# A change to a kernel

A Trainium2 kernel in Tile for eight cores. Each change is traced through the code before it is run; then its result is given, and at the end why.

## The inputs

From the reference program:

~~~python
kernel_name = 'mk_macaron_d1_jaxref_r8_b718cc'
~~~

The reference program's inputs, by name, type and shape, before any split over the cores:

~~~text
L0_attn_x: bfloat16 [8, 256, 128]
L0_attn_W_q: bfloat16 [128, 128]
L0_attn_W_k: bfloat16 [128, 128]
L0_attn_W_v: bfloat16 [128, 128]
L0_attn_W_o: bfloat16 [128, 128]
L0_ffn_gate_w: bfloat16 [8, 128]
L0_ffn_shared_gate: bfloat16 [256, 128]
L0_ffn_shared_up: bfloat16 [256, 128]
L0_ffn_shared_down: bfloat16 [128, 256]
L0_ffn_r_gate: bfloat16 [8, 256, 128]
L0_ffn_r_up: bfloat16 [8, 256, 128]
L0_ffn_r_down: bfloat16 [8, 128, 256]
~~~

## The kernel

This version passes the check below.

~~~python
import math
import numpy as np
import concourse.bass as bass
from concourse import mybir
A = mybir.AluOpType
F = mybir.ActivationFunctionType
X = mybir.AxisListType.X
BF = mybir.dt.bfloat16
F16 = mybir.dt.float16
F32 = mybir.dt.float32
U32 = mybir.dt.uint32
H = 128
NE = 8
EPS = 1e-5
SAFE = (70.0 * 8.0**0.5) ** 2
GROUPS = [list(range(8))]
ET = mybir.EngineType
def input_shard_spec():
    return {"L0_attn_x": (("core_a", "core_b", "hbm"), None, None)}
def _tables():
    import ml_dtypes
    d = np.arange(H) % 8
    freq = np.exp(-math.log(10000.0) * (2.0 * (d // 2)) / 8.0)
    col = np.arange(256)
    pos = 2 * (col % 128) + col // 128
    ang = freq[:, None] * pos[None, :]
    c = np.cos(ang)
    s = np.sin(ang) * np.where(d % 2 == 0, -1.0, 1.0)[:, None]
    sc = 8.0**-0.25
    cs = np.stack([c * sc, c * sc, s * sc, s * sc], axis=1).reshape(H, 4 * 256)
    i = np.arange(H)
    ident = np.eye(H)
    swap = np.eye(H)[i ^ 1]
    block = (i[:, None] // 8 == i[None, :] // 8).astype(np.float64)
    idt = np.concatenate([ident, swap, block], axis=1)
    jm = np.zeros((H, 4))
    for j in range(4):
        jm[:, j] = (np.arange(H) % 32) // 8 == j
    cols = np.concatenate([np.arange(H)[:, None], np.zeros((H, 1)), jm, np.full((H, 2), -0.5)], axis=1)
    idt = np.concatenate([idt, cols], axis=1)
    return idt.astype(ml_dtypes.bfloat16), cs.astype(ml_dtypes.bfloat16)
class Ctx:
    pass
def kernel(tc, ins, outs):
    nc = tc.nc
    V, S, P, T = nc.vector, nc.scalar, nc.gpsimd, nc.tensor
    out = outs[0]
    id_np, cs_np = _tables()
    id_d = nc.inline_tensor(id_np, name="mk_const_id")
    cb_d = nc.inline_tensor(cs_np, name="mk_const_cs")
    with tc.sbuf_pool(name="w", bufs=1) as wp:
        k = Ctx()
        def wt(name, shape, dt=BF):
            return wp.tile(shape, dt, name=name)
        k.x = wt("x", [128, 2, H])
        idt = wt("idt", [128, 392])
        cb = wt("cb", [128, 1024])
        cf = wt("cf", [128, 8], F32)
        gw = wt("gw", [8, H])
        sgn = wt("sgn", [128, 2, 128])
        sun = wt("sun", [128, 2, 128])
        sdn = wt("sdn", [128, 256])
        wn = wt("wn", [128, 4, 128])
        sgT = wt("sgT", [128, 1, 256])
        suT = wt("suT", [128, 1, 256])
        sdT = wt("sdT", [128, 2, 128])
        rgT = wt("rgT", [128, 1, 2048])
        ruT = wt("ruT", [128, 1, 2048])
        rdT = wt("rdT", [128, 2, 1024])
        wT = wt("wT", [128, 4, 128])
        xin = ins["L0_attn_x"][:, :, :].rearrange("b t h -> (b t) h")
        nc.sync.dma_start(out=k.x[:], in_=xin.rearrange("(p j) h -> p j h", j=2))
        def tr(t, ap):
            nc.sync.dma_start_transpose(out=t[:], in_=ap)
        nc.scalar.dma_start(out=idt[:], in_=id_d[:, :])
        P.dma_start(out=gw[:], in_=ins["L0_ffn_gate_w"][:, :])
        tr(ruT, ins["L0_ffn_r_up"][:, :, :].rearrange("e f h -> (e f) h"))
        nc.sync.dma_start(out=sgn[:], in_=ins["L0_ffn_shared_gate"][:, :].rearrange("(f p) h -> p f h", p=128))
        nc.sync.dma_start(out=sun[:], in_=ins["L0_ffn_shared_up"][:, :].rearrange("(f p) h -> p f h", p=128))
        nc.sync.dma_start(out=sdn[:], in_=ins["L0_ffn_shared_down"][:, :])
        tr(rgT, ins["L0_ffn_r_gate"][:, :, :].rearrange("e f h -> (e f) h"))
        tr(rdT, ins["L0_ffn_r_down"][:, :, :].rearrange("e h f -> (e h) f"))
        for i, w in enumerate("qkvo"):
            nc.sync.dma_start(out=wn[:, i], in_=ins["L0_attn_W_" + w][:, :])
        nc.sync.dma_start(out=cb[:], in_=cb_d[:, :])
        ident = idt[:, 0:128]
        swap = idt[:, 128:256]
        block = idt[:, 256:384]
        ctab = cb[:, 0:512].rearrange("p (a t) -> p a t", a=2)
        stab = cb[:, 512:1024].rearrange("p (a t) -> p a t", a=2)
        iotap = cf[:, 0:1]
        jmask = cf[:, 2:6]
        mh = wt("mh", [128, 2], F32)
        V.memset(mh[:], -0.5)
        mhalf = mh[:]
        wqT, wkT, wvT, woT = (wT[:, i] for i in range(4))
        junk = wt("junk", [128, 512])
        V.memset(junk[:], 0.0)
        preload = wt("preload", [128, 1], F32)
        S.activation(preload[:], junk[:, 0:1], F.Silu)
        ones = wt("ones", [128, 128])
        V.memset(ones[:], 1.0)
        vaug = wt("vaug", [128, 2, 16, 9])
        V.memset(vaug[:], 1.0)
        iota = wt("iota", [128, 1024], F16)
        P.iota(iota[:], pattern=[[1, 1024]], base=0, channel_multiplier=0, allow_small_or_imprecise_dtypes=True)
        gwT = wt("gwT", [128, 8])
        nsg = wt("nsg", [128, 8], F32)
        gwc = wt("gwc", [8, 128], F32)
        gws = wt("gws", [8, 1], F32)
        gwn = wt("gwn", [8, 2, 128])
        gwT2 = wt("gwT2", [128, 2, 8])
        wog = wt("wog", [128, 2, 8])
        wsw = wt("wsw", [128, 2, 128])
        m8b = wt("m8b", [128, 2, 8], F32)
        lgs = wt("lgs", [128, 2, 8], F32)
        ixb_ = wt("ixb_", [128, 2, 8], U32)
        def warm(dst, n, rhs=None):
            for _ in range(n):
                T.matmul(
                    dst, lhsT=junk[:, 0:128], rhs=junk[:] if rhs is None else rhs,
                    start=True, stop=True, skip_group_check=True,
                )
        def stats(sp, xt, n):
            st = sp.tile([128, 2, 6], F32, name=f"st{n}")
            mv = sp.tile([128, 2, 2], F32, name=f"mv{n}")
            rs = sp.tile([128, 2], F32, name=f"rs{n}")
            nmr = sp.tile([128, 2], F32, name=f"nmr{n}")
            ve = sp.tile([128, 2], F32, name=f"ve{n}")
            for j in range(2):
                V.bn_stats(st[:, j], xt[:, j])
            for j in range(2):
                V.bn_aggr(mv[:, j], st[:, j])
            V.tensor_scalar(ve[:], mv[:, :, 1], EPS, None, A.add)
            P.tensor_tensor(rs[:], ve[:], mhalf, A.pow)
            return mv, rs, nmr
        def normed(sp, xt, mv, rs, nmr, n):
            y = sp.tile([128, 2, H], BF, name=f"y{n}")
            V.scalar_tensor_tensor(nmr[:], mv[:, :, 0], -1.0, rs[:], A.mult, A.mult)
            for j in range(2):
                S.activation(y[:, j], xt[:, j], F.Identity, bias=nmr[:, j : j + 1], scale=rs[:, j : j + 1])
            return y
        def pick(lg, m8, ix):
            for j in range(2):
                V.max(m8[:, j], lg[:, j])
            for j in range(2):
                V.max_index(ix[:, j], m8[:, j], lg[:, j])
        def ffn(xt, n, out_dt, lgin=None):
            first = n == 1
            with tc.sbuf_pool(name=f"f{n}", bufs=1) as sp, tc.psum_pool(name=f"fp{n}", bufs=1, reuse_waits="tile") as pp:
                def ps(name, tag, shape, dt=F32):
                    bufs = {"misc": 1, "gu": 6, "acc": 1}[tag]
                    return pp.tile(shape, dt, name=f"{name}{n}", tag=tag, bufs=bufs)
                def sb(name, shape, dt=BF):
                    return sp.tile(shape, dt, name=f"{name}{n}")
                acc = ps("acc", "acc", [128, 2, 256])
                accf = acc[:].rearrange("p j t -> p (j t)")
                if first:
                    m8, ix = sb("m8", [128, 2, 8], F32), sb("ix", [128, 2, 8], U32)
                    warm(accf, 5)
                    px = ps("px", "gu", [128, 2, 128], BF)
                    xT = sb("xT", [128, 2, 128])
                    for j in range(2):
                        T.transpose(px[:, j], xt[:, j], ident)
                    S.copy(xT[:], px[:])
                    pg = ps("pg", "misc", [128, 8], BF)
                    T.transpose(pg[:], gw[:], ident[0:8, 0:8])
                    warm(accf, 1)
                else:
                    m8, ix = m8b, ixb_
                mv, rs, nmr = stats(sp, xt, n)
                if not first:
                    pick(lgin, m8, ix)
                if first:
                    V.tensor_copy(cf[:], idt[:, 384:392])
                    V.tensor_copy(gwT[:], pg[:])
                    center_gate()
                    lg = ps("lg", "gu", [128, 3, 8])
                    for j in range(2):
                        T.matmul(lg[:, j], lhsT=xT[:, j], rhs=gwT[:], start=True, stop=True)
                    T.matmul(lg[:, 2], lhsT=ones[:], rhs=gwT[:], start=True, stop=True)
                    L = sb("L", [128, 2, 8], F32)
                    V.tensor_scalar(nsg[:], lg[:, 2], -1.0, None, A.mult)
                    for j in range(2):
                        V.scalar_tensor_tensor(L[:, j], nsg[:], mv[:, j, 0:1], lg[:, j], A.mult, A.add)
                    pick(L, m8, ix)
                key = sb("key", [128, 2], F32)
                idf = sb("idf", [128, 2], F32)
                z = sb("z", [128, 2], F32)
                th = sb("th", [128, 2], F32)
                rss = sb("rss", [128, 2], F32)
                D = sb("D", [128, 2, 1024])
                def onehot(q, j):
                    c = slice(q * 512, q * 512 + 512)
                    eng = P if (q, j) == (1, 1) and not first else V
                    eng.tensor_scalar(D[:, j, c], iota[:, c], key[:, j : j + 1], None, A.is_equal)
                def gate_score():
                    V.tensor_tensor(z[:], m8[:, :, 0], rs[:], A.mult)
                    S.activation(th[:], z[:], F.Tanh, scale=0.5)
                    return normed(sp, xt, mv, rs, nmr, n)
                if first:
                    y = gate_score()
                V.tensor_scalar(key[:], ix[:, :, 0], 128.0, iotap, A.mult, A.add)
                V.tensor_copy(idf[:], ix[:, :, 0])
                onehot(0, 0)
                if not first:
                    y = gate_score()
                onehot(0, 1)
                onehot(1, 0)
                onehot(1, 1)
                V.scalar_tensor_tensor(rss[:], th[:], 1.0, rs[:], A.add, A.mult)
                ys = sb("ys", [128, 2, H])
                for j in range(2):
                    V.tensor_scalar(ys[:, j], xt[:, j], mv[:, j, 0:1], rss[:, j : j + 1], A.subtract, A.mult)
                if first:
                    warm(accf, 3)
                    p1 = ps("p1", "gu", [128, 7, 128], BF)
                    for f in range(2):
                        T.transpose(p1[:, f], sgn[:, f], ident)
                        T.transpose(p1[:, 2 + f], sun[:, f], ident)
                        T.transpose(p1[:, 4 + f], sdn[:, f * 128 : f * 128 + 128], ident)
                    S.copy(sgT[:, 0], p1[:, 0:2].rearrange("p a b -> p (a b)"))
                    S.copy(suT[:, 0], p1[:, 2:4].rearrange("p a b -> p (a b)"))
                    for i in range(2):
                        T.transpose(p1[:, 6, i * 8 : i * 8 + 8], gwn[:, i], ident[0:8, 0:8])
                    late["p1"] = p1
                warm(accf, 3, D[:, 1, 0:512])
                warm(accf, 2, D[:, 1, 512:1024])
                pT = ps("pT", "misc", [128, 2, 128], BF)
                yT = sb("yT", [128, 2, 128])
                for j in range(2):
                    T.transpose(pT[:, j], y[:, j], ident)
                S.copy(yT[:], pT[:])
                yTf = yT[:].rearrange("p j t -> p (j t)")
                xe = sb("gu", [128, NE, 2, 128])
                def gather(q):
                    for j in range(2):
                        pe = ps("pe", "gu", [128, 4, 128])
                        T.matmul(pe[:], lhsT=ys[:, j], rhs=D[:, j, q * 512 : q * 512 + 512], start=True, stop=True)
                        dst = xe[:, q * 4 : q * 4 + 4, j]
                        if j == 0:
                            S.activation(dst, pe[:], F.Copy, scale=0.5)
                        else:
                            V.tensor_scalar(dst, pe[:], 0.5, None, A.mult)
                dg = sb("dg", [128, 2, 128])
                for j in range(2):
                    V.tensor_scalar(dg[:, j], ident, idf[:, j : j + 1], None, A.mult)
                gather(0)
                gather(1)
                ixs = sb("ixs", [128, 256])
                M = sb("M", [128, NE, 256])
                ixb = ps("ixb", "misc", [128, 2, 128])
                for j in range(2):
                    T.matmul(ixb[:, j], lhsT=ones[:], rhs=dg[:, j], start=True, stop=True)
                S.copy(ixs[:], ixb[:].rearrange("p j t -> p (j t)"))
                pool_e = (6, 7)
                for e in range(NE):
                    eng = P if e in pool_e else V
                    eng.tensor_scalar(M[:, e], ixs[:], float(e), None, A.is_equal)
                gs = ps("gs", "gu", [128, 2, 256])
                us = ps("us", "gu", [128, 2, 256])
                for f in range(2):
                    T.matmul(gs[:, f], lhsT=sgT[:, 0, f * 128 : f * 128 + 128], rhs=yTf, start=True, stop=True)
                for f in range(2):
                    T.matmul(us[:, f], lhsT=suT[:, 0, f * 128 : f * 128 + 128], rhs=yTf, start=True, stop=True)
                ss = sb("ss", [128, 2, 256])
                us_ = sb("us_", [128, 2, 256])
                hs = sb("hs", [128, 2, 256])
                S.activation(ss[:], gs[:], F.Silu)
                S.copy(us_[:], us[:])
                P.tensor_tensor(hs[:], ss[:], us_[:], A.mult)
                def expand(w, f):
                    t = ps("r", "gu", [128, 256])
                    for e in range(NE):
                        c = e * 256 + f * 128
                        T.matmul(
                            t[:], lhsT=w[:, 0, c : c + 128], rhs=xe[:, e].rearrange("p j t -> p (j t)"),
                            start=(e == 0), stop=(e == NE - 1),
                        )
                    return t
                h = sb("h", [128, 2, 256])
                sg = sb("sg", [128, 2, 256])
                hm = sb("hm", [128, NE, 2, 256])
                def down(w, lh, last=False):
                    for j in range(2):
                        T.matmul(
                            acc[:, j, 0:128], lhsT=lh[:, j * 128 : j * 128 + 128], rhs=w,
                            start=down.first, stop=last, skip_group_check=True,
                        )
                        down.first = False
                down.first = True
                order = [0, 1, 6, 2, 3, 4, 7, 5]
                for f in range(2):
                    g = expand(rgT, f)
                    S.activation(sg[:, f], g[:], F.Silu)
                    if f == 0:
                        if first:
                            S.copy(sdT[:], late["p1"][:, 4:6])
                            S.copy(gwT2[:].rearrange("p a e -> p (a e)"), late["p1"][:, 6, 0:16])
                    u = expand(ruT, f)
                    if f == 1:
                        for e in order:
                            down(rdT[:, 0, e * 128 : e * 128 + 128], hm[:, e, 0])
                        for fs in range(2):
                            down(sdT[:, fs], hs[:, fs])
                    V.tensor_tensor(h[:, f], sg[:, f], u[:], A.mult)
                    for e in order:
                        eng = P if e in pool_e else V
                        eng.tensor_tensor(hm[:, e, f], h[:, f], M[:, e], A.mult)
                for e in order:
                    down(rdT[:, 1, e * 128 : e * 128 + 128], hm[:, e, 1], e == order[-1])
                if first:
                    prep_late(ps)
                xo = wt(f"xo{n}", [128, 2, H], out_dt)
                V.scalar_tensor_tensor(xo[:], acc[:, :, 0:128], 0.5, xt[:], A.mult, A.add)
            return xo
        late = {}
        def prep_late(ps):
            p2 = ps("p2", "gu", [128, 4, 128], BF)
            p3 = ps("p3", "gu", [128, 2, 128])
            for i in range(4):
                T.transpose(p2[:, i], wn[:, i], ident)
            for i in range(2):
                T.matmul(p3[:, i], lhsT=wn[:, i], rhs=swap, start=True, stop=True)
            S.activation(preload[:], ones[:, 0:1], F.Exp)
            S.copy(wT[:], p2[:])
            S.copy(wsw[:], p3[:])
        def center_gate():
            V.tensor_reduce(gws[:], gw[:], X, A.add)
            P.tensor_scalar(gws[:], gws[:], 1.0 / H, None, A.mult)
            P.tensor_tensor(gwc[:], gw[:], gws[:].broadcast_to([8, 128]), A.subtract)
            P.tensor_copy(gwn[:, 0], gwc[:])
            P.tensor_tensor(gwn[:, 1], gwc[:], gwn[:, 0], A.subtract)
        def attn(xt):
            n = 2
            with tc.sbuf_pool(name="at", bufs=1) as sp, tc.psum_pool(name="ap", bufs=1, reuse_waits="tile") as pp:
                def sb(name, shape, dt=BF):
                    return sp.tile(shape, dt, name=f"a_{name}")
                def ps(name, tag, shape, dt=F32):
                    return pp.tile(shape, dt, name=f"p_{name}", tag=tag, bufs={"s": 3, "m": 2}[tag])
                t1, t2, q, sq = (sb(nm, [128, 2, 256]) for nm in ("t1", "t2", "q", "sq"))
                km = sb("km", [128, 4, 256])
                E = sb("E", [128, 4, 4, 2, 256])
                a = sb("a", [128, 2, H])
                mv, rs, nmr = stats(sp, xt, n)
                pab = [ps(f"pab{i}", "s", [128, 2, 256]) for i in range(2)]
                junkp = ps("junk", "s", [128, 512])[:]
                pw = ps("wog", "m", [128, 8])
                pT = ps("yT", "m", [128, 2, 128], BF)
                yT = sb("yT", [128, 2, 128])
                y = sb("y", [128, 2, H])
                warm(junkp, 5)
                for i in range(2):
                    T.matmul(pw[:], lhsT=wn[:, 3], rhs=gwT2[:, i], start=(i == 0), stop=(i == 1))
                V.tensor_copy(wog[:, 0], pw[:])
                V.tensor_tensor(wog[:, 1], pw[:], wog[:, 0], A.subtract)
                for j in range(2):
                    V.tensor_scalar(y[:, j], xt[:, j], mv[:, j, 0:1], rs[:, j : j + 1], A.subtract, A.mult)
                warm(junkp, 5)
                for j in range(2):
                    T.transpose(pT[:, j], y[:, j], ident)
                V.tensor_copy(yT[:], pT[:])
                yTf = yT[:].rearrange("p j t -> p (j t)")
                for i, w in enumerate((wqT, wkT)):
                    T.matmul(pab[0][:, i], lhsT=w, rhs=yTf, start=True, stop=True)
                for i in range(2):
                    T.matmul(pab[1][:, i], lhsT=wsw[:, i], rhs=yTf, start=True, stop=True)
                pv = ps("pv", "m", [128, 2, 128])
                for j in range(2):
                    T.matmul(pv[:, j], lhsT=yT[:, j], rhs=wvT, start=True, stop=True)
                S.activation(sq[:], pab[0][:], F.Square)
                n2 = ps("n2", "m", [128, 2, 256])
                T.matmul(n2[:].rearrange("p a t -> p (a t)"), lhsT=block, rhs=sq[:].rearrange("p a t -> p (a t)"), start=True, stop=True)
                S.copy(vaug[:, :, :, 0:8], pv[:].rearrange("p j (h d) -> p j h d", d=8))
                V.tensor_tensor(t2[:], stab, pab[1][:], A.mult)
                V.tensor_tensor(t1[:], ctab, pab[0][:], A.mult)
                nm2 = sb("nm2", [128, 2], F32)
                safe = sb("safe", [128, 1], F32)
                safeb = sb("safeb", [128, 1])
                V.tensor_reduce(nm2[:], n2[:], X, A.max)
                V.tensor_tensor(q[:], t1[:], t2[:], A.add)
                V.tensor_scalar(safe[:], nm2[:, 0:1], nm2[:, 1:2], SAFE, A.mult, A.is_le)
                for j in range(4):
                    V.tensor_scalar(km[:, j], q[:, 1], jmask[:, j : j + 1], safe[:], A.mult, A.mult)
                V.tensor_copy(safeb[:], safe[:])
                o = ps("o", "m", [128, 2, 16, 9])
                begun = [True]
                def scores(j, gp):
                    st = ps("st", "s", [128, 2, 2, 256])
                    for i in range(2):
                        for gg in range(2):
                            r = 32 * (2 * gp + gg)
                            T.matmul(
                                st[:, gg, i], lhsT=km[r : r + 32, j, i * 128 : i * 128 + 128],
                                rhs=q[r : r + 32, 0], start=True, stop=True, tile_position=(r, 0),
                            )
                    if (j, gp) == (3, 1):
                        for gg in range(2):
                            S.activation(E[:, j, 2 * gp + gg], st[:, gg], F.Exp)
                    else:
                        S.activation(E[:, j, 2 * gp : 2 * gp + 2], st[:], F.Exp)
                def values(j, gp):
                    for gg in range(2):
                        g = 2 * gp + gg
                        for lt in range(2):
                            for i in range(2):
                                T.matmul(
                                    o[:, lt, 4 * g + j], lhsT=E[:, j, g, i, lt * 128 : lt * 128 + 128],
                                    rhs=vaug[:, i, 4 * g + j], start=begun[0], stop=(i == 1), skip_group_check=True,
                                )
                                begun[0] = False
                units = [(j, gp) for j in range(4) for gp in range(2)]
                for u in range(2):
                    scores(*units[u])
                hi = sb("xhi", [128, 2, 128])
                lo = sb("xlo", [128, 2, 128])
                xT = sb("xT", [128, 4, 128])
                flag = sb("flag", [1, 1], mybir.dt.int32)
                for u in range(8):
                    if u + 2 < 8:
                        scores(*units[u + 2])
                    if u == 0:
                        V.tensor_copy(hi[:], xt[:])
                        V.tensor_tensor(lo[:], xt[:], hi[:], A.subtract)
                    if u == 2:
                        pf = ps("flag", "m", [1, 1])
                        T.matmul(pf[:], lhsT=safeb[:], rhs=ones[:, 0:1], start=True, stop=True)
                        V.tensor_scalar(flag[:], pf[:], 128.0, None, A.subtract)
                    if u == 3:
                        px = ps("px", "m", [128, 4, 128], BF)
                        for j in range(2):
                            T.transpose(px[:, j], hi[:, j], ident)
                            T.transpose(px[:, 2 + j], lo[:, j], ident)
                        V.tensor_copy(xT[:], px[:])
                    values(*units[u])
                lg = ps("lg", "m", [128, 2, 8])
                lgf = [True]
                def lmm(j, lhsT, rhs, stop=False):
                    T.matmul(lg[:, j], lhsT=lhsT, rhs=rhs, start=lgf[0], stop=stop, skip_group_check=True)
                    lgf[0] = False
                for j in range(2):
                    lmm(j, xT[:, j], gwT2[:, 0])
                    lmm(j, xT[:, j], gwT2[:, 1])
                    lmm(j, xT[:, 2 + j], gwT2[:, 0])
                ri = sb("ri", [128, 2, 16], F32)
                V.reciprocal(ri[:], o[:, :, :, 8])
                V.tensor_tensor(
                    a[:].rearrange("p j (h d) -> p j h d", d=8), o[:, :, :, 0:8],
                    ri[:, :, :, None].broadcast_to([128, 2, 16, 8]), A.mult,
                )
                rv = nc.values_load(flag[:], min_val=-128, max_val=0)
                with tc.If(rv < 0):
                    exact(sb, ps, q, a)
                S.activation(preload[:], junk[:, 0:1], F.Silu)
                pT = ps("aT", "s", [128, 2, 128], BF)
                aT = sb("aT", [128, 2, 128])
                for j in range(2):
                    T.transpose(pT[:, j], a[:, j], ident)
                V.tensor_copy(aT[:], pT[:])
                po = ps("wo", "s", [128, 2, 128])
                for j in range(2):
                    T.matmul(po[:, j], lhsT=aT[:, j], rhs=woT, start=True, stop=True)
                for j in range(2):
                    lmm(j, aT[:, j], wog[:, 0])
                    lmm(j, aT[:, j], wog[:, 1], True)
                junkp = ps("warm", "s", [128, 2, 256])
                warm(junkp[:].rearrange("p a b -> p (a b)"), 6)
                xo = wt("x2", [128, 2, H], F32)
                V.tensor_tensor(xo[:], xt[:], po[:], A.add)
                S.copy(lgs[:], lg[:])
            return xo
        def exact(sb, ps, q, a):
            kh = sb("xkh", [128, 256])
            o = sb("xo", [128, 2, 16, 9], F32)
            nm = sb("xnm", [128, 1], F32)
            pr = sb("xpr", [128, 2, 128])
            prT = sb("xprT", [128, 2, 128])
            ri = sb("xri", [128, 2, 16], F32)
            with tc.For_i(0, 16) as hd:
                V.tensor_tensor(kh[:], q[:, 1], block[:, bass.ds(hd * 8, 1)].broadcast_to([128, 256]), A.mult)
                for lt in range(2):
                    st = ps("xst", "s", [128, 256])
                    T.matmul(st[:], lhsT=q[:, 0, lt * 128 : lt * 128 + 128], rhs=kh[:], start=True, stop=True)
                    V.tensor_reduce(nm[:], st[:], X, A.max, negate=True)
                    S.activation(pr[:], st[:].rearrange("p (i t) -> p i t", i=2), F.Exp, bias=nm[:])
                    pt = ps("xpt", "s", [128, 2, 128], BF)
                    for i in range(2):
                        T.transpose(pt[:, i], pr[:, i], ident)
                    V.tensor_copy(prT[:], pt[:])
                    po = ps("xpo", "s", [128, 9])
                    for i in range(2):
                        T.matmul(
                            po[:], lhsT=prT[:, i], rhs=vaug[:, i, bass.ds(hd, 1), :].rearrange("p a d -> p (a d)"),
                            start=(i == 0), stop=(i == 1),
                        )
                    V.tensor_copy(o[:, lt, bass.ds(hd, 1), :].rearrange("p a d -> p (a d)"), po[:])
            V.reciprocal(ri[:], o[:, :, :, 8])
            V.tensor_tensor(
                a[:].rearrange("p j (h d) -> p j h d", d=8), o[:, :, :, 0:8],
                ri[:, :, :, None].broadcast_to([128, 2, 16, 8]), A.mult,
            )
        with tc.manual_schedule(engines={ET.PE, ET.Activation, ET.DVE, ET.Pool}):
            x1 = ffn(k.x, 1, F32)
            x2 = attn(x1)
            x3 = ffn(x2, 3, BF, lgs)
            gate = P.nop()
        tc.hold_ready_signals(GROUPS, gate.ins)
        every = wt("every", [128, 8, 256])
        with tc.collective(replica_groups=GROUPS, shared_outs=[every[:]], sems=1) as cc:
            (recv,) = cc.sems
            cc.remote_dma_broadcast_einops(
                every[:], x3[:].rearrange("p j h -> p (j h)"), remote_sem=recv, repeat="R p f -> S p R f"
            )
            cc.wait_inc(recv, 16, acquire=[every[:]])
        nc.sync.dma_start(out=out[:, :, :].rearrange("r (p j) h -> p r (j h)", j=2), in_=every[:])
~~~

## The check

Each version is built for the chip and then run in the instruction-level simulator with its race detector on. The run must end, and the outputs must be finite and agree with the reference within bounds. A version can fail by a data race, a semaphore race, a deadlock, NaN or inf, wrong values, a read of memory that it has not written, or a refusal by the build. The simulator fills memory that was never written with NaN and refuses most reads of bytes that still belong to an earlier tile. Tile gives a tile its slot at its first write; tiles of one tag take their slots in the order in which the code first writes them, while other ready work may be reordered; a deadlock over slots is found when the kernel is built.

## Change 1, to the kernel above

~~~diff
--- before.py
+++ after.py
@@ -12,6 +12,8 @@
 H = 128
 NE = 8
 EPS = 1e-5
+CAP = 64
+NS = NE * CAP
 SAFE = (70.0 * 8.0**0.5) ** 2
 GROUPS = [list(range(8))]
 ET = mybir.EngineType
@@ -29,33 +31,34 @@
     sc = 8.0**-0.25
     cs = np.stack([c * sc, c * sc, s * sc, s * sc], axis=1).reshape(H, 4 * 256)
     i = np.arange(H)
-    ident = np.eye(H)
+    jm = np.stack([i % 32 // 8 == j for j in range(4)], axis=1)
+    slots = np.tile(CAP * np.arange(NE), (H, 2))
+    experts = np.tile(np.arange(NE), (H, 1))
+    id1 = np.concatenate([np.eye(H), jm, experts, slots], axis=1)
     swap = np.eye(H)[i ^ 1]
-    block = (i[:, None] // 8 == i[None, :] // 8).astype(np.float64)
-    idt = np.concatenate([ident, swap, block], axis=1)
-    jm = np.zeros((H, 4))
-    for j in range(4):
-        jm[:, j] = (np.arange(H) % 32) // 8 == j
-    cols = np.concatenate([np.arange(H)[:, None], np.zeros((H, 1)), jm, np.full((H, 2), -0.5)], axis=1)
-    idt = np.concatenate([idt, cols], axis=1)
-    return idt.astype(ml_dtypes.bfloat16), cs.astype(ml_dtypes.bfloat16)
+    block = i[:, None] // 8 == i[None, :] // 8
+    before = i[:, None] < i[None, :]
+    id2 = np.concatenate([before, block, swap], axis=1)
+    return [t.astype(ml_dtypes.bfloat16) for t in (id1, id2, cs)]
 class Ctx:
     pass
 def kernel(tc, ins, outs):
     nc = tc.nc
     V, S, P, T = nc.vector, nc.scalar, nc.gpsimd, nc.tensor
     out = outs[0]
-    id_np, cs_np = _tables()
-    id_d = nc.inline_tensor(id_np, name="mk_const_id")
+    id1_np, id2_np, cs_np = _tables()
+    id1_d = nc.inline_tensor(id1_np, name="mk_const_id1")
+    id2_d = nc.inline_tensor(id2_np, name="mk_const_id2")
     cb_d = nc.inline_tensor(cs_np, name="mk_const_cs")
     with tc.sbuf_pool(name="w", bufs=1) as wp:
         k = Ctx()
         def wt(name, shape, dt=BF):
             return wp.tile(shape, dt, name=name)
         k.x = wt("x", [128, 2, H])
-        idt = wt("idt", [128, 392])
+        id1 = wt("id1", [128, 156])
+        id2 = wt("id2", [128, 384])
         cb = wt("cb", [128, 1024])
-        cf = wt("cf", [128, 8], F32)
+        cf = wt("cf", [128, 12], F32)
         gw = wt("gw", [8, H])
         sgn = wt("sgn", [128, 2, 128])
         sun = wt("sun", [128, 2, 128])
@@ -72,24 +75,27 @@
         nc.sync.dma_start(out=k.x[:], in_=xin.rearrange("(p j) h -> p j h", j=2))
         def tr(t, ap):
             nc.sync.dma_start_transpose(out=t[:], in_=ap)
-        nc.scalar.dma_start(out=idt[:], in_=id_d[:, :])
+        nc.scalar.dma_start(out=id1[:], in_=id1_d[:, :])
+        nc.sync.dma_start(out=id2[:], in_=id2_d[:, :])
         P.dma_start(out=gw[:], in_=ins["L0_ffn_gate_w"][:, :])
-        tr(ruT, ins["L0_ffn_r_up"][:, :, :].rearrange("e f h -> (e f) h"))
         nc.sync.dma_start(out=sgn[:], in_=ins["L0_ffn_shared_gate"][:, :].rearrange("(f p) h -> p f h", p=128))
         nc.sync.dma_start(out=sun[:], in_=ins["L0_ffn_shared_up"][:, :].rearrange("(f p) h -> p f h", p=128))
         nc.sync.dma_start(out=sdn[:], in_=ins["L0_ffn_shared_down"][:, :])
+        tr(ruT, ins["L0_ffn_r_up"][:, :, :].rearrange("e f h -> (e f) h"))
         tr(rgT, ins["L0_ffn_r_gate"][:, :, :].rearrange("e f h -> (e f) h"))
         tr(rdT, ins["L0_ffn_r_down"][:, :, :].rearrange("e h f -> (e h) f"))
         for i, w in enumerate("qkvo"):
             nc.sync.dma_start(out=wn[:, i], in_=ins["L0_attn_W_" + w][:, :])
         nc.sync.dma_start(out=cb[:], in_=cb_d[:, :])
-        ident = idt[:, 0:128]
-        swap = idt[:, 128:256]
-        block = idt[:, 256:384]
+        ident = id1[:, 0:128]
+        slot0 = id1[:, 140:156]
+        before = id2[:, 0:128]
+        block = id2[:, 128:256]
+        swap = id2[:, 256:384]
         ctab = cb[:, 0:512].rearrange("p (a t) -> p a t", a=2)
         stab = cb[:, 512:1024].rearrange("p (a t) -> p a t", a=2)
-        iotap = cf[:, 0:1]
-        jmask = cf[:, 2:6]
+        jmask = cf[:, 0:4]
+        experts = cf[:, 4:12]
         mh = wt("mh", [128, 2], F32)
         V.memset(mh[:], -0.5)
         mhalf = mh[:]
@@ -102,8 +108,8 @@
         V.memset(ones[:], 1.0)
         vaug = wt("vaug", [128, 2, 16, 9])
         V.memset(vaug[:], 1.0)
-        iota = wt("iota", [128, 1024], F16)
-        P.iota(iota[:], pattern=[[1, 1024]], base=0, channel_multiplier=0, allow_small_or_imprecise_dtypes=True)
+        iota = wt("iota", [128, NS], F16)
+        P.iota(iota[:], pattern=[[1, NS]], base=0, channel_multiplier=0, allow_small_or_imprecise_dtypes=True)
         gwT = wt("gwT", [128, 8])
         nsg = wt("nsg", [128, 8], F32)
         gwc = wt("gwc", [8, 128], F32)
@@ -172,7 +178,7 @@
                 if not first:
                     pick(lgin, m8, ix)
                 if first:
-                    V.tensor_copy(cf[:], idt[:, 384:392])
+                    V.tensor_copy(cf[:], id1[:, 128:140])
                     V.tensor_copy(gwT[:], pg[:])
                     center_gate()
                     lg = ps("lg", "gu", [128, 3, 8])
@@ -184,79 +190,67 @@
                     for j in range(2):
                         V.scalar_tensor_tensor(L[:, j], nsg[:], mv[:, j, 0:1], lg[:, j], A.mult, A.add)
                     pick(L, m8, ix)
-                key = sb("key", [128, 2], F32)
-                idf = sb("idf", [128, 2], F32)
+                oh = sb("oh", [128, 2, 8])
+                sel = sb("sel", [128, 2, 8], F32)
+                slot = sb("slot", [128, 2], F32)
+                over = sb("over", [128, 1], F32)
+                flag = sb("flag", [1, 1], mybir.dt.int32)
                 z = sb("z", [128, 2], F32)
                 th = sb("th", [128, 2], F32)
                 rss = sb("rss", [128, 2], F32)
-                D = sb("D", [128, 2, 1024])
-                def onehot(q, j):
-                    c = slice(q * 512, q * 512 + 512)
-                    eng = P if (q, j) == (1, 1) and not first else V
-                    eng.tensor_scalar(D[:, j, c], iota[:, c], key[:, j : j + 1], None, A.is_equal)
-                def gate_score():
-                    V.tensor_tensor(z[:], m8[:, :, 0], rs[:], A.mult)
-                    S.activation(th[:], z[:], F.Tanh, scale=0.5)
-                    return normed(sp, xt, mv, rs, nmr, n)
+                D = sb("D", [128, 2, NS])
+                ys = sb("ys", [128, 2, H])
+                V.tensor_tensor(
+                    oh[:], experts[:, None, :].broadcast_to([128, 2, 8]), ix[:, :, 0:1].broadcast_to([128, 2, 8]), A.is_equal
+                )
+                pos = ps("pos", "misc", [128, 3, 8])
+                ohf = oh[:].rearrange("p j e -> p (j e)")
+                posf = pos[:, 0:2].rearrange("p j e -> p (j e)")
+                T.matmul(posf, lhsT=ident, rhs=slot0, start=True, stop=False, skip_group_check=True)
+                T.matmul(posf, lhsT=before, rhs=ohf, start=False, stop=False, skip_group_check=True)
+                T.matmul(pos[:, 1], lhsT=ones[:], rhs=oh[:, 0], start=False, stop=True, skip_group_check=True)
+                for j in range(2):
+                    T.matmul(pos[:, 2], lhsT=ones[:], rhs=oh[:, j], start=False, stop=(j == 1), skip_group_check=True)
+                V.tensor_tensor(z[:], m8[:, :, 0], rs[:], A.mult)
+                S.activation(th[:], z[:], F.Tanh, scale=0.5)
+                y = normed(sp, xt, mv, rs, nmr, n)
+                V.tensor_tensor(sel[:], oh[:], pos[:, 0:2], A.mult)
+                V.tensor_reduce(slot[:], sel[:], X, A.add)
+                V.tensor_reduce(over[:], pos[:, 2], X, A.max)
+                for j in range(2):
+                    V.tensor_scalar(D[:, j], iota[:], slot[:, j : j + 1], None, A.is_equal)
+                V.scalar_tensor_tensor(rss[:], th[:], 1.0, rs[:], A.add, A.mult)
+                for j in range(2):
+                    V.tensor_scalar(ys[:, j], xt[:, j], mv[:, j, 0:1], rss[:, j : j + 1], A.subtract, A.mult)
+                V.tensor_scalar(flag[:], over[0:1], float(CAP), None, A.subtract)
                 if first:
-                    y = gate_score()
-                V.tensor_scalar(key[:], ix[:, :, 0], 128.0, iotap, A.mult, A.add)
-                V.tensor_copy(idf[:], ix[:, :, 0])
-                onehot(0, 0)
-                if not first:
-                    y = gate_score()
-                onehot(0, 1)
-                onehot(1, 0)
-                onehot(1, 1)
-                V.scalar_tensor_tensor(rss[:], th[:], 1.0, rs[:], A.add, A.mult)
-                ys = sb("ys", [128, 2, H])
-                for j in range(2):
-                    V.tensor_scalar(ys[:, j], xt[:, j], mv[:, j, 0:1], rss[:, j : j + 1], A.subtract, A.mult)
-                if first:
-                    warm(accf, 3)
                     p1 = ps("p1", "gu", [128, 7, 128], BF)
                     for f in range(2):
                         T.transpose(p1[:, f], sgn[:, f], ident)
                         T.transpose(p1[:, 2 + f], sun[:, f], ident)
                         T.transpose(p1[:, 4 + f], sdn[:, f * 128 : f * 128 + 128], ident)
+                    for i in range(2):
+                        T.transpose(p1[:, 6, i * 8 : i * 8 + 8], gwn[:, i], ident[0:8, 0:8])
                     S.copy(sgT[:, 0], p1[:, 0:2].rearrange("p a b -> p (a b)"))
                     S.copy(suT[:, 0], p1[:, 2:4].rearrange("p a b -> p (a b)"))
-                    for i in range(2):
-                        T.transpose(p1[:, 6, i * 8 : i * 8 + 8], gwn[:, i], ident[0:8, 0:8])
-                    late["p1"] = p1
-                warm(accf, 3, D[:, 1, 0:512])
-                warm(accf, 2, D[:, 1, 512:1024])
+                warm(accf, 2, D[:, 0])
                 pT = ps("pT", "misc", [128, 2, 128], BF)
                 yT = sb("yT", [128, 2, 128])
                 for j in range(2):
                     T.transpose(pT[:, j], y[:, j], ident)
                 S.copy(yT[:], pT[:])
                 yTf = yT[:].rearrange("p j t -> p (j t)")
-                xe = sb("gu", [128, NE, 2, 128])
-                def gather(q):
+                xe = sb("xe", [128, NS])
+                hf = NS // 2
+                for q in range(2):
+                    pe = ps("pe", "gu", [128, hf])
+                    c = slice(q * hf, q * hf + hf)
                     for j in range(2):
-                        pe = ps("pe", "gu", [128, 4, 128])
-                        T.matmul(pe[:], lhsT=ys[:, j], rhs=D[:, j, q * 512 : q * 512 + 512], start=True, stop=True)
-                        dst = xe[:, q * 4 : q * 4 + 4, j]
-                        if j == 0:
-                            S.activation(dst, pe[:], F.Copy, scale=0.5)
-                        else:
-                            V.tensor_scalar(dst, pe[:], 0.5, None, A.mult)
-                dg = sb("dg", [128, 2, 128])
-                for j in range(2):
-                    V.tensor_scalar(dg[:, j], ident, idf[:, j : j + 1], None, A.mult)
-                gather(0)
-                gather(1)
-                ixs = sb("ixs", [128, 256])
-                M = sb("M", [128, NE, 256])
-                ixb = ps("ixb", "misc", [128, 2, 128])
-                for j in range(2):
-                    T.matmul(ixb[:, j], lhsT=ones[:], rhs=dg[:, j], start=True, stop=True)
-                S.copy(ixs[:], ixb[:].rearrange("p j t -> p (j t)"))
-                pool_e = (6, 7)
-                for e in range(NE):
-                    eng = P if e in pool_e else V
-                    eng.tensor_scalar(M[:, e], ixs[:], float(e), None, A.is_equal)
+                        T.matmul(pe[:], lhsT=ys[:, j], rhs=D[:, j, c], start=(j == 0), stop=(j == 1))
+                    if q == 0:
+                        S.activation(xe[:, c], pe[:], F.Copy, scale=0.5)
+                    else:
+                        V.tensor_scalar(xe[:, c], pe[:], 0.5, None, A.mult)
                 gs = ps("gs", "gu", [128, 2, 256])
                 us = ps("us", "gu", [128, 2, 256])
                 for f in range(2):
@@ -266,54 +260,112 @@
                 ss = sb("ss", [128, 2, 256])
                 us_ = sb("us_", [128, 2, 256])
                 hs = sb("hs", [128, 2, 256])
+                h = sb("h", [128, 2, NS])
+                sg = sb("sg", [128, 2, NS])
+                Dt = sb("Dt", [128, 2, 4, 128])
+                ob = sb("ob", [128, 4, 128])
                 S.activation(ss[:], gs[:], F.Silu)
-                S.copy(us_[:], us[:])
-                P.tensor_tensor(hs[:], ss[:], us_[:], A.mult)
                 def expand(w, f):
-                    t = ps("r", "gu", [128, 256])
+                    t = ps("r", "gu", [128, NS])
                     for e in range(NE):
                         c = e * 256 + f * 128
                         T.matmul(
-                            t[:], lhsT=w[:, 0, c : c + 128], rhs=xe[:, e].rearrange("p j t -> p (j t)"),
-                            start=(e == 0), stop=(e == NE - 1),
+                            t[:, e * CAP : e * CAP + CAP], lhsT=w[:, 0, c : c + 128], rhs=xe[:, e * CAP : e * CAP + CAP],
+                            start=True, stop=True,
                         )
                     return t
-                h = sb("h", [128, 2, 256])
-                sg = sb("sg", [128, 2, 256])
-                hm = sb("hm", [128, NE, 2, 256])
-                def down(w, lh, last=False):
-                    for j in range(2):
-                        T.matmul(
-                            acc[:, j, 0:128], lhsT=lh[:, j * 128 : j * 128 + 128], rhs=w,
-                            start=down.first, stop=last, skip_group_check=True,
-                        )
-                        down.first = False
-                down.first = True
-                order = [0, 1, 6, 2, 3, 4, 7, 5]
+                us2 = []
                 for f in range(2):
                     g = expand(rgT, f)
                     S.activation(sg[:, f], g[:], F.Silu)
-                    if f == 0:
-                        if first:
-                            S.copy(sdT[:], late["p1"][:, 4:6])
-                            S.copy(gwT2[:].rearrange("p a e -> p (a e)"), late["p1"][:, 6, 0:16])
-                    u = expand(ruT, f)
-                    if f == 1:
-                        for e in order:
-                            down(rdT[:, 0, e * 128 : e * 128 + 128], hm[:, e, 0])
-                        for fs in range(2):
-                            down(sdT[:, fs], hs[:, fs])
-                    V.tensor_tensor(h[:, f], sg[:, f], u[:], A.mult)
-                    for e in order:
-                        eng = P if e in pool_e else V
-                        eng.tensor_tensor(hm[:, e, f], h[:, f], M[:, e], A.mult)
-                for e in order:
-                    down(rdT[:, 1, e * 128 : e * 128 + 128], hm[:, e, 1], e == order[-1])
+                    us2.append(expand(ruT, f))
+                S.copy(us_[:], us[:])
+                P.tensor_tensor(hs[:], ss[:], us_[:], A.mult)
+                V.tensor_tensor(h[:, 0], sg[:, 0], us2[0][:], A.mult)
+                for q in range(2):
+                    c = slice(q * hf, q * hf + hf)
+                    V.tensor_tensor(h[:, 1, c], sg[:, 1, c], us2[1][:, c], A.mult)
+                dT = ps("dT", "misc", [128, 2, 4, 128], BF)
+                for j in range(2):
+                    for r in range(4):
+                        T.transpose(dT[:, j, r], D[:, j, r * 128 : r * 128 + 128], ident)
+                if first:
+                    S.copy(sdT[:], p1[:, 4:6])
+                    S.copy(gwT2[:].rearrange("p a e -> p (a e)"), p1[:, 6, 0:16])
+                S.copy(Dt[:, 0], dT[:, 0])
+                V.tensor_copy(Dt[:, 1], dT[:, 1])
+                o = [ps(f"o{q}", "gu", [128, 2, 128]) for q in range(2)]
+                def down(q, f):
+                    for e in range(4 * q, 4 * q + 4):
+                        b = (e % 2) * CAP
+                        T.matmul(
+                            o[q][b : b + CAP, (e // 2) % 2], lhsT=h[:, f, e * CAP : e * CAP + CAP],
+                            rhs=rdT[:, f, e * 128 : e * 128 + 128], start=(f == 0 and e % 4 < 2), stop=(f == 1),
+                            tile_position=(0, b), skip_group_check=True,
+                        )
+                for q in range(2):
+                    down(q, 0)
+                rv = nc.values_load(flag[:], min_val=-CAP, max_val=256 - CAP)
+                with tc.If(rv > 0):
+                    routed_exact(sb, ps, xt, ix, ys, Dt)
+                for fs in range(2):
+                    for j in range(2):
+                        T.matmul(
+                            acc[:, j, 0:128], lhsT=hs[:, fs, j * 128 : j * 128 + 128], rhs=sdT[:, fs],
+                            start=(fs == 0 and j == 0), stop=False, skip_group_check=True,
+                        )
+                for q in range(2):
+                    down(q, 1)
+                S.copy(ob[:, 0:2], o[0][:])
+                V.tensor_copy(ob[:, 2:4], o[1][:])
+                for r in range(4):
+                    for j in range(2):
+                        T.matmul(
+                            acc[:, j, 0:128], lhsT=Dt[:, j, r], rhs=ob[:, r], start=False, stop=(r == 3), skip_group_check=True,
+                        )
                 if first:
                     prep_late(ps)
                 xo = wt(f"xo{n}", [128, 2, H], out_dt)
                 V.scalar_tensor_tensor(xo[:], acc[:, :, 0:128], 0.5, xt[:], A.mult, A.add)
             return xo
+        def routed_exact(sb, ps, xt, ix, ys, Dt):
+            idf = sb("idf", [128, 2], F32)
+            dg = sb("dg", [128, 2, 128])
+            ixs = sb("ixs", [128, 256])
+            yst = sb("yst", [128, 256])
+            M = sb("M", [128, 256])
+            xm = sb("xm", [128, 256])
+            sg = sb("sgx", [128, 256])
+            h = sb("hx", [128, 2, 256])
+            V.memset(Dt[:], 0.0)
+            V.tensor_copy(idf[:], ix[:, :, 0])
+            pt = ps("xt", "gu", [128, 2, 128], BF)
+            pi = ps("xi", "gu", [128, 2, 128])
+            for j in range(2):
+                V.tensor_scalar(dg[:, j], ident, idf[:, j : j + 1], None, A.mult)
+                T.transpose(pt[:, j], ys[:, j], ident)
+                T.matmul(pi[:, j], lhsT=ones[:], rhs=dg[:, j], start=True, stop=True)
+            V.tensor_scalar(yst[:], pt[:].rearrange("p j t -> p (j t)"), 0.5, None, A.mult)
+            V.tensor_copy(ixs[:], pi[:].rearrange("p j t -> p (j t)"))
+            with tc.For_i(0, NE) as e:
+                V.tensor_scalar(M[:], ixs[:], experts[:, bass.ds(e, 1)], None, A.is_equal)
+                V.tensor_tensor(xm[:], yst[:], M[:], A.mult)
+                for f in range(2):
+                    g = ps("xg", "gu", [128, 256])
+                    u = ps("xu", "gu", [128, 256])
+                    c = bass.ds(e * 256 + f * 128, 128)
+                    T.matmul(g[:], lhsT=rgT[:, 0, c], rhs=xm[:], start=True, stop=True)
+                    T.matmul(u[:], lhsT=ruT[:, 0, c], rhs=xm[:], start=True, stop=True)
+                    S.activation(sg[:], g[:], F.Silu)
+                    V.tensor_tensor(h[:, f], sg[:], u[:], A.mult)
+                for j in range(2):
+                    po = ps("xp", "gu", [128, 128])
+                    for f in range(2):
+                        T.matmul(
+                            po[:], lhsT=h[:, f, j * 128 : j * 128 + 128], rhs=rdT[:, f, bass.ds(e * 128, 128)],
+                            start=(f == 0), stop=(f == 1),
+                        )
+                    V.scalar_tensor_tensor(xt[:, j], po[:], 0.5, xt[:, j], A.mult, A.add)
         late = {}
         def prep_late(ps):
             p2 = ps("p2", "gu", [128, 4, 128], BF)
@@ -356,7 +408,7 @@
                 V.tensor_tensor(wog[:, 1], pw[:], wog[:, 0], A.subtract)
                 for j in range(2):
                     V.tensor_scalar(y[:, j], xt[:, j], mv[:, j, 0:1], rs[:, j : j + 1], A.subtract, A.mult)
-                warm(junkp, 5)
+                warm(junkp, 3)
                 for j in range(2):
                     T.transpose(pT[:, j], y[:, j], ident)
                 V.tensor_copy(yT[:], pT[:])
~~~

### Trace

1. Hunks in order.
 - Constants: CAP=64, NS=512.
 - `_tables`: `id1` = eye(128)+jm(4)+experts(8)+slots(16) = 156 columns; `id2` = before, block, swap.
 - Tiles: `id1`, `id2`, and `cf` widened to 12.
 - DMAs: id1 on scalar, id2 on sync, `ruT` transpose moved down.
 - Views: ident, slot0, before, block, swap, jmask, experts; `iota` cut to 512.
 - ffn: key/M/ixs/hm removed; oh, pos, slot, Dt, ob, over and flag added, D and xe resized; `misc` carries pos, pT, dT among others; `gu` carries p1, pe, gs, us, r×4, o×2 among others.
 - A new `If` calls `routed_exact`.
 - attn: one `warm` goes from 5 to 3.

2. Tables. `id1` ends at 128+4+8+16=156, which is the tile width. `cf` copies 128:140, so `cf[:, 0:4]` is jm and `cf[:, 4:12]` is 0..7. `slot0` is 140:156, twice 0,64,..,448; all are exact in bf16. The bool pieces concatenate with a float eye and are cast. `iotap` and `idt` have no remaining reader. `cf` is written in the first ffn before `oh` reads experts and before attn reads jmask.

3. Does `pos` hold correct ranks? `T.matmul(posf, lhsT=ident, rhs=slot0, start=True...)` clears the bank bits and writes columns 0..15 with 64e. `before` has K=i, M=m, value i<m, so lhsT.T@oh counts earlier tokens in the same half; it adds, since the bits are set. `pos[:, 1]` adds the total of half 0. `pos[:, 2]` has clear bits: j=0 overwrites and j=1 adds, giving the counts. The Trainium skill's PSUM page gives exactly this overwrite-or-add rule. A token of expert 3 with 10 predecessors gets 192+10=202.

4. Operands. `oh` compares F32 with U32; the Vector page says integers are converted to fp32, and 0..7 are exact. `sel` reads one PSUM input, and so do the `h` products. F16 iota to 511 is exact. `over[0:1]` is [1,1], matching `flag`; an integer-valued fp32 minus 64 goes to int32. Counts run to 256, so the range -64..192 holds them.

5. `xe`: q=0 covers slots 0:256, q=1 covers 256:512, accumulated over j with start at j=0. Output is [h, slot], 1 KiB. The 0.5 undoes the factor (tanh+1), as before. `expand` writes e*64..e*64+64 with start and stop on each matmul; clearing other columns' bits does no harm because nothing accumulates there. Columns 0:512 fp32 fill one bank.

6. `down`, the suspect place. Does a start erase another group? q=0, f=0:
 - e=0: b=0, block 0, start, clears partitions 0..63.
 - e=1: b=64, block 0, start, clears partitions 64..127.
 - e=2: b=0, block 1, no start, bits clear, overwrites.
 - e=3: the same at b=64.
 For f=1 nothing starts and all four add. The zero region is per quadrant, so e=1's clear spares e=0. M=64, K=128 and tile_position (0,b) agree with the output's start partition; these are different column tiles, which may share a bank on disjoint partitions. For q=1, e=4 has e%4=0, and the pattern repeats.

7. Layout back: e lies at partition (e%2)*64+rank, block (e//2)%2 of o[q], so `ob` row r=e//2. Slot e*64+rank = 128r+(e%2)*64+rank. `dT[:, j, r]` transposes D columns r*128.., so the partitions of `Dt[:, j, r]` are the same slots. Expert 5: r=2, partitions 64.., `o[1]` block 0, `ob[:, 2]`. Consistent. `dT` is 2·4·128·2 = 2048 bytes, one bank. ScalarE reads `dT[:, 0]` and VectorE reads `dT[:, 1]` of the same bank, a collision if concurrent; the framework's bank tracker serializes two engines within one tensor, which removes it.

8. `acc`: warms write it, then `start=(fs == 0 and j == 0)` clears the bank; j=1 overwrites, fs=1 adds, and `Dt`/`ob` add. No start follows, so the sum survives. All of `acc[:, :, 0:128]` is written.

9. Slots under fixed engine order. `misc` (1 buffer): pg is released by `gwT`, pos by the `over` reduce, pT by the yT copy, then dT. VectorE reaches `over` needing only pos, whose inputs `oh` precede it. `gu` (6): px, lg, p1, pe0, pe1, gs fill six; us takes px's, g0 lg's, u0 and g1 those of pe0 and pe1, u1 that of gs after `ss`. At that point p1, us, g0, u0, g1, u1 occupy six. o0 needs g0 (freed by sg0). o1 needs g1 (sg1) or us (`us_`, next on ScalarE). p1 goes at the gwT2 copy. Each release waits on a PE instruction earlier than the blocked one: `S.copy(Dt[:, 0]...)` waits on dT, which PE issues before o. No cycle. Banks are 1+6+1=8.

10. P feeds `gwn` for p1's last transposes; center_gate is issued earlier and reads only gw. `hs` is ready after `us_`, and its matmuls come after the `If`. `sdT` and `gwT2` are copied before the `If`, ahead of their readers.

11. `If`. `values_load` follows the write of `flag`; every engine's earlier work is independent of the branch. If taken: o0 and o1 stay open, leaving four slots for xt, xi and then xg, xu, xg, xu, xp, xp; xg is freed by Silu and xu by the product, so four suffice. Every tile there is written before it is read. `V.memset(Dt[:], 0.0)` zeroes the slot route; overflowing tokens collide to finite values, so 0·ob is finite. The loop adds 0.5·po to `xt`, and the final line adds 0.5·acc. The scale is right.

12. Is the bf16 rounding of `xt` in the first ffn harmful? `k.x` is BF, so an overflow there rounds once per token (other experts add 0). With a mean of 32 per expert and a limit of 64, random routing should not reach it. In the second ffn xt is F32. Residual risk only. Register-offset lhsT slices such as `rgT[:, 0, c]` must build; the attention branch already uses such offsets in rhs and vector operands, and no printed line settles lhsT.

13. DMA moves: transposes remain on one queue, and plain copies beside them need nothing. Space shrinks (M, hm and the wide D are gone). The shorter warm changes timing only.

14. Weighing. Nothing was found to fail. The riskiest new access is the f=1 accumulation into `o[q]` after two starts in one bank; it is closed by `start=(f == 0 and e % 4 < 2)` with the quadrant-wide clear. What remains is the unseen builder's view of register-offset weights and the overflow branch. The forecast is a pass.

Verdict before the run: it passes the check (chance of passing: 77 in 100).

### Result

The version deadlocked.

~~~text
concourse.bass_interp.DeadlockException: Deadlock detected!
Tile xt1_370 (needed by I-359, BassTileConditionalBlock from kernel.py::309) is waiting for a slot of tag 'gu' of pool 'fp1' (bufs=6); only 2 of that tag's slots are held (by o01_335, o11_336), but this control-flow block can't start until as many are free as its body uses.
If the tiles on a line above must be live at the same time, raise bufs= for their tag or give some of them another tag.
Core 0, ins I-414, InstMatmult from kernel.py::313 deadlocked waiting for instruction I-359, BassTileConditionalBlock from kernel.py::309 to start in instruction I-414
Core 0, ins I-415, InstMatmult from kernel.py::313 deadlocked waiting for instruction I-414, InstMatmult from kernel.py::313 to start in instruction I-415
Core 0, ins I-416, InstMatmult from kernel.py::313 deadlocked waiting for instruction I-415, InstMatmult from kernel.py::313 to start in instruction I-416
Core 0, ins I-418, InstMatmult from kernel.py::301 deadlocked waiting for instruction I-417, InstMatmult from kernel.py::313 to start in instruction I-418
Core 0, ins I-419, InstMatmult from kernel.py::301 deadlocked waiting for instruction I-418, InstMatmult from kernel.py::301 to start in instruction I-419
Core 0, ins I-420, InstMatmult from kernel.py::301 deadlocked waiting for instruction I-418, InstMatmult from kernel.py::301 to start in instruction I-420
Core 0, ins I-420, InstMatmult from kernel.py::301 deadlocked waiting for instruction I-419, InstMatmult from concourse/kerne
~~~

## Trying a fix

The build reports that the conditional block I-359 cannot start: xt1_370 wants a `gu` slot of pool fp1 (bufs=6), and o01_335 and o11_336 hold two. The last line is cut. `down(q, 0)` writes both `o` tiles before the `If`; they are read only by the `ob` copies after it, so four slots are free. `routed_exact` makes eight `gu` tiles: xt, xi, two xg, two xu, two xp. Their reuse inside the block does not count: likely the demand is capped at bufs, all six, since `exact` passes with six `s` tiles on three slots and none held. The I-414 matmul then waits for the block. The repair must leave `gu` empty at the `If`; first writing `o` after it does so, without another PSUM bank, for both ffn calls.

~~~diff
--- before.py
+++ after.py
@@ -304,9 +304,9 @@
                             tile_position=(0, b), skip_group_check=True,
                         )
-                for q in range(2):
-                    down(q, 0)
                 rv = nc.values_load(flag[:], min_val=-CAP, max_val=256 - CAP)
                 with tc.If(rv > 0):
                     routed_exact(sb, ps, xt, ix, ys, Dt)
+                for q in range(2):
+                    down(q, 0)
                 for fs in range(2):
                     for j in range(2):
~~~

Slots are given at the first write, so neither `o` tile is held at the `If`. The last reads of gs, us, p1 and the four expand tiles all stand before it, leaving six free slots. Inside, xt and xi are read before the loop, so it can also have all six. Order within each `o` bank is unchanged. The remaining risk is a fault hidden by this one, chiefly register-offset `lhsT` in the branch; a pass is likelier. Chance of passing: 81 in 100.

The patched version passed the check.

The pass confirms that a block entered with no `gu` slot held can start; since the body makes eight tiles and six slots were enough, its demand is at most six, and the deadlock with four free puts it above four. The exact figure, and so the cap at `bufs`, stays an inference. It was not run on a chip. The patch cures the fault and keeps the rest of change 1; only the place of `down(q, 0)` moves behind the branch. "The repair must leave `gu` empty" is too strong: `routed_exact` could instead be cut to fit the four free slots.

## Why change 1 failed

The message gives the deciding rule: a control-flow block needs as many free slots as its body uses before it starts. Here the holders were released only by work that follows the block, which closes the cycle. Before the change this FFN had no `If`, and the one in `attn` met no held `s` slot, because each `st` tile had already been read by its `F.Exp` activation.

On a chip. The build stops while the instructions are being ordered, so no program exists and nothing reaches a chip.

The trace in hindsight. Step 11 reached the place, counted "four slots for xt, xi and then xg, xu, xg, xu, xp, xp", and closed it with "four suffice" because `xg` is freed by Silu and `xu` by the product. It assumed that turnover inside the body lets the block start on fewer free slots than the body uses. Tile schedules everything inside an `If` as one discrete unit, so the slots that its body uses must be free before it starts, and the body's eight tiles should have been set against the four slots that `o0` and `o1`, which step 11 itself called open, left free.

The passing kernel's `exact` gave a comparison that was not made: it too recycles slots inside a body, but none of its tag is held on entry. Step 9's "No cycle" holds only without the block's own demand. The register-offset `lhsT` that step 12 left open also stands in the patched version, so the build accepts it.

To carry over. When a conditional body is placed between the first write and last read of pool tiles, compare the tiles of that tag that the body makes with the slots that the held tiles leave free, and do not count on recycling within the body to fit that remainder. With no slot of the tag held on entry, a body may make more tiles than `bufs`, as both `exact` and the patched version show. If the body does not fit, first write the held tiles after the block, read them for the last time before it, give some tiles another tag or more slots where PSUM has room, or make the body use fewer.
